# A change to a kernel

A Trainium2 kernel in raw Bass. Each change is traced through the code before it is run; then its result is given, and at the end why.

## The inputs

From the reference program:

~~~python
kernel_name = 'mk_gnn_preln_d4_gnn_r32_db1a64'
~~~

The reference program's inputs, by name, type and shape:

~~~text
x: float32 [3125, 256]
src: int32 [53125]
dst: int32 [53125]
edge_attr_3: float32 [53125, 3]
edge_type_3: int32 [53125]
edge_weight: float32 [53125]
node_type_4: int32 [3125]
L0_gnn_W: float32 [256, 256]
L0_gnn_b: float32 [256]
L0_gnn_W1: float32 [256, 256]
L0_gnn_b1: float32 [256]
L0_gnn_W2: float32 [256, 256]
L0_gnn_b2: float32 [256]
L1_gnn_W: float32 [256, 256]
L1_gnn_b: float32 [256]
L2_gnn_W_Q: float32 [3, 4, 8, 32, 32]
L2_gnn_W_K: float32 [3, 4, 8, 32, 32]
L2_gnn_W_V: float32 [3, 4, 8, 32, 32]
L2_gnn_W_E: float32 [3, 3, 8, 32, 32]
L2_gnn_mu: float32 [3, 8, 3]
L2_gnn_Wo: float32 [3, 256, 256]
L2_gnn_bo: float32 [3, 256]
L2_gnn_ln1_g: float32 [3, 256]
L2_gnn_ln1_b: float32 [3, 256]
L2_gnn_ln2_g: float32 [3, 256]
L2_gnn_ln2_b: float32 [3, 256]
L2_gnn_w1: float32 [3, 256, 1024]
L2_gnn_b1: float32 [3, 1024]
L2_gnn_w2: float32 [3, 1024, 256]
L2_gnn_b2: float32 [3, 256]
L2_gnn_out_g: float32 [256]
L2_gnn_out_b: float32 [256]
L3_gnn_W: float32 [256, 256]
L3_gnn_a_src: float32 [8, 32]
L3_gnn_a_dst: float32 [8, 32]
L3_gnn_edge_W: float32 [256, 3]
L3_gnn_edge_b: float32 [256]
L3_gnn_bias: float32 [256]
~~~

## The kernel

This version passes the check below. Parts that the changes do not touch are left out, as marked.

~~~python
import concourse.bass as bass
from concourse import mybir
from contextlib import ExitStack
F32 = mybir.dt.float32
I32 = mybir.dt.int32
U8 = mybir.dt.uint8
ALU = mybir.AluOpType
ACT = mybir.ActivationFunctionType
AX = mybir.AxisListType
P = 128
N = 3125
NB = 25
NP = NB * P
D = 256
H = 8
HD = D // H
HC = HD + 1
VC = H * HC
# ... lines 19 to 25 left out
KT = 4
# ... lines 27 to 30 left out
WT = 16
WP, WQ, WG = WT // 2, WT // 4, NT // WT
# ... lines 33 to 36 left out
FAR = 1.0e30
SRC, DST = 0, 1
assert NPR % (2 * GP) == 0 and NB % U == 0 and T % 22 == 0 and NT % WT == 0 and NT % 4 == 0 and CH <= P
def wait(eng, sem, value):
    if isinstance(value, int) and value <= 0:
        return
    eng.wait_ge(sem, value)
    if not isinstance(value, int):
        eng.nop(nofuse=True)
# ... lines 46 to 49 left out
def spread(ap, axis, count):
    shape = list(ap.shape)
    shape.insert(axis, count)
    return ap.unsqueeze(axis).broadcast_to(shape)
# ... lines 54 to 58 left out
class Stage:
# ... lines 60 to 71 left out
    def sb(self, name, shape, dt=F32):
        return self.stack.enter_context(self.nc.sbuf_tensor(f"{self.name}_{name}", shape, dt))
    def ps(self, name, shape, dt=F32):
        return self.stack.enter_context(self.nc.psum_tensor(f"{self.name}_{name}", shape, dt))
# ... lines 76 to 114 left out
def load_edges(nc, c, a):
    with Stage(nc, "edges") as st:
# ... lines 117 to 124 left out
        total = st.ps("total", [P, NB + 1])
        flips = [st.ps(f"flips{s}", [P, 512]) for s in range(2)]
        product = [st.ps(f"product{s}", [P, 512]) for s in range(2)]
# ... lines 128 to 255 left out
def source_degrees(nc, c):
# ... lines 257 to 260 left out
    with Stage(nc, "degrees") as st:
        size, size_i, nothing = st.sb("size", [P, NB]), st.sb("size_i", [P, NB], I32), st.sb("nil", [P, NB])
# ... lines 263 to 272 left out
        sums, degree = st.ps("sums", [HI, 512]), st.ps("degree", [P, 512])
        rows = st.ps("rows", [P, 512])
# ... lines 275 to 391 left out
def load_pairs(nc, c, copies):
    with Stage(nc, "meta") as st:
# ... lines 394 to 402 left out
        meta_ps = [st.ps(f"meta_ps{f}", [P, 4, P]) for f in range(4)]
        key_ps, some_ps = st.ps("key_ps", [CH, 4, P]), st.ps("some_ps", [P, 512])
        origin_ps, heads_ps = some_ps[0:CH, 0:4], some_ps[0:H, P:2 * P]
        first_ps, last_ps = st.ps("first_ps", [H, NT]), st.ps("last_ps", [H, NT])
# ... lines 407 to 425 left out
        def _(dve):
# ... lines 427 to 431 left out
            dve.tensor_copy(ends[:, 0, :], c.ident[:, 0:1].broadcast_to([P, H]))
            dve.tensor_copy(ends[:, 1, :], c.ident[:, P - 1:P].broadcast_to([P, H]))
            dve.tensor_scalar(clipped[:, :, :], c.raw[:, :, :, 0], float(NP - 1), None, ALU.min).then_inc(clipped_ready, 1)
            dve.memset(masks[:, :, :, :], -FAR)
# ... lines 436 to 462 left out
            dve.tensor_scalar(masks[:, :, 0, 1:], differ[:, :, 1:], -FAR, None, ALU.mult)
            then(dve.tensor_scalar(masks[:, :, 1, 0:P - 1], differ[:, :, 1:], -FAR, None, ALU.mult))
            then(dve.tensor_tensor(differ[:, :, :], key_t[:, :, :], spread(key_t[:, :, 0], 2, P), ALU.not_equal))
            then(dve.tensor_scalar(masks[:, :, 2, :], differ[:, :, :], -FAR, None, ALU.mult))
            then(dve.tensor_tensor(differ[:, :, :], key_t[:, :, :], spread(key_t[:, :, P - 1], 2, P), ALU.not_equal))
            then(dve.tensor_scalar(masks[:, :, 3, :], differ[:, :, :], -FAR, None, ALU.mult))
# ... lines 469 to 472 left out
            dve.tensor_scalar(c.links[:, 0:2 * NT], apart[:, :, :].rearrange("p t s -> p (t s)"), -FAR, None, ALU.mult)
# ... lines 474 to 574 left out
def linear(nc, c, name, source, weights, columns, finish, after=None):
    with Stage(nc, name) as st:
        here, here_ready = [st.sb(f"here{s}", [P, D]) for s in range(2)], st.sem("here_ready")
        turned = [st.sb(f"turned{s}", [P, 2, P]) for s in range(2)]
        flips = [st.ps(f"flips{s}", [P, 2, P]) for s in range(2)]
        product = [st.ps(f"product{s}", [P, columns]) for s in range(2)]
# ... lines 581 to 631 left out
def two_layers(nc, c, name, source, w1, b1, chunks, func, w2, finish):
    with Stage(nc, name) as st:
# ... lines 634 to 636 left out
        flips = st.ps("flips", [P, 2, P])
        before = [st.ps(f"before{s}", [P, chunks, P]) for s in range(2)]
        product = [st.ps(f"product{s}", [P, D]) for s in range(2)]
# ... lines 640 to 701 left out
def spread_sum(nc, c, name):
    ring, hots, wides = 4, 3, 8
    with Stage(nc, name) as st:
# ... lines 705 to 714 left out
        mixed = [st.ps(f"mixed{s}", [P, 4, 2, P]) for s in range(2)]
        message = [st.ps(f"message{s}", [P, 4, D]) for s in range(2)]
# ... lines 717 to 721 left out
        added = [st.sem(f"added{k}") for k in range(KT)]
# ... lines 723 to 727 left out
        def _(pool):
# ... lines 729 to 732 left out
            for n in range(quads):
                pool.wait_ge(row_ready, n + 1)
                for u in range(4):
                    if u % 2 == 0:
                        pool.wait_ge(delivered, 2 * n + u // 2 + 1)
                    wait(pool, added[u], 16 * n)
                    pool.indirect_dma_start(c.sum_rows[u],
                                            bass.IndirectOffsetOnAxis(ap=row_of[:, 4 * n + u:4 * n + u + 1], axis=0),
                                            rows[n % ring][:, u, :], None, compute_op=ALU.add).then_inc(added[u], 16)
            for k in range(KT):
                pool.wait_ge(added[k], 16 * quads)
        @block.sync
        def _(sp):
            def load_wide(n):
                if n < quads:
# ... lines 748 to 750 left out
                    sp.dma_start(wide[n % wides][:, :, :].rearrange("p t e -> p (t e)"),
                                 own.broadcast_to([P, 4 * P])).then_inc(wide_landed[n % wides], 16)
# ... lines 753 to 817 left out
        def _(act):
            def deliver(n):
                for i in range(2):
                    act.wait_ge(message_ready, 2 * n + i + 1)
                    for k in range(2):
                        wait(act, added[2 * i + k], 16 * (n - ring + 1))
# ... lines 824 to 872 left out
def between_sums(nc, c, name, bias, w1, b1, w2, b2, w):
    CN, held = NB // U, 4
# ... lines 875 to 887 left out
    with Stage(nc, name) as st:
        others = [st.sb(f"other{k}", [P, NB, D])[:, :, :] for k in range(2)]
# ... lines 890 to 897 left out
        flips = [st.ps(f"flips{s}", [P, 512]) for s in range(2)]
        before = [st.ps(f"before{s}", [P, 512]) for s in range(2)]
        product = [st.ps(f"product{s}", [P, 512]) for s in range(held)]
# ... lines 901 to 922 left out
        def _(dve):
# ... lines 924 to 944 left out
            def add_up(t):
                i = drawn[(UP, t)]
                dve.wait_ge(product_ready, i + 1)
                dve.tensor_tensor(part[:, t % 2, :], product[i % held][:, 0:D], b2, ALU.add).then_inc(mid, 1)
# ... lines 949 to 968 left out
            def scale_next(t):
                i = drawn[(NEXT, t)]
                dve.wait_ge(product_ready, i + 1)
                dve.tensor_scalar(c.q[:, t, 0:D], product[i % held][:, 0:D], c.dinv[:, DST, t:t + 1], None, ALU.mult
# ... lines 973 to 1047 left out
        def _(pe):
# ... lines 1049 to 1055 left out
            def work(i):
# ... lines 1057 to 1065 left out
                if kind == NEXT:
                    p = drawn[(NEXT, t)]
                    wait(pe, product_free, p - held + 1)
                    for k in range(2):
                        last = pe.matmul(product[p % held][:, 0:D], turned[i % 3][:, k, :], w[:, k, :], start=k == 0,
                                         stop=k == 1)
                    last.then_inc(product_ready, 1)
            def down(t):
                p = drawn[(UP, t)]
                pe.wait_ge(hidden_ready, t + 1)
                wait(pe, product_free, p - held + 1)
                for j in range(2):
                    last = pe.matmul(product[p % held][:, 0:D], hidden[t % 2][:, j, :], w2[:, j, :], start=j == 0, stop=j == 1)
# ... lines 1079 to 1086 left out
def gather_sum(nc, c, name, table, target, encode, offset):
    ring, hots_held, held, dblock, codes = 8, 3, 4, 4, 6
    with Stage(nc, name) as st:
        rows = [st.sb(f"rows{s}", [P, 4, D]) for s in range(ring)]
        hot = [st.sb(f"hot{s}", [P, 4, P]) for s in range(hots_held)]
        sums = [st.ps(f"sums{s}", [P, 512]) for s in range(held)]
# ... lines 1093 to 1095 left out
        code = [st.sb(f"code{s}", [P, 2, D]) for s in range(codes)]
        code_ps = [st.ps(f"code_ps{s}", [P, 2, D]) for s in range(dblock)]
        landed = [st.sem(f"landed{s}") for s in range(ring)]
        hot_ready, sums_ready, added, cleared, coded, code_ready = (
            st.sem(x) for x in ("hot_ready", "sums_ready", "added", "cleared", "coded", "code_ready"))
        code_stored = [st.sem(f"code_stored{s}") for s in range(codes)]
# ... lines 1102 to 1104 left out
        def _(pool):
            for n in range(NT // 4):
                wait(pool, sums_ready, 2 * (n - ring + 1))
# ... lines 1108 to 1115 left out
        def _(dve):
            def mark(n):
                wait(dve, sums_ready, 2 * (n - hots_held + 1))
                dve.tensor_tensor(hot[n % hots_held][:, :, :], spread(c.count[:, :], 1, 4),
                                  spread(c.local[:, 4 * n:4 * n + 4], 2, P), ALU.is_equal).then_inc(hot_ready, 1)
            def add(j, b):
                wait(dve, sums_ready, j + 1)
                if j:
                    wait(dve, added, j)
# ... lines 1125 to 1127 left out
                dve.tensor_tensor(to, to, sums[j % held][:, 0:D], ALU.add).then_inc(added, 1)
            def shift(j):
                if j < NT // 2:
                    wait(dve, coded, j + 1)
                    wait(dve, code_stored[j % codes], 16 * (j // codes))
                    dve.scalar_tensor_tensor(code[j % codes][:, :, :], code_ps[j % dblock][:, :, :], 0.0,
                                             spread(offset, 1, 2), ALU.max, ALU.add).then_inc(code_ready, 1)
            for n in range(hots_held):
                mark(n)
            dve.tensor_tensor(place[:, :], c.ident[:, 0:FT], c.ident[:, FT:2 * FT], ALU.add).then_inc(spread_out, 1)
            dve.wait_ge(spread_out, 1)
            dve.tensor_tensor(place[:, :], place[:, :], c.ident[:, 2 * FT:3 * FT], ALU.add).then_inc(spread_out, 1)
            dve.wait_ge(spread_out, 2)
            dve.tensor_tensor(place[:, :], place[:, :], c.ident[:, 3 * FT:4 * FT], ALU.add).then_inc(spread_out, 1)
            dve.wait_ge(spread_out, 3)
            dve.tensor_tensor(wide[:, :, :], spread(encode, 1, FT), spread(place[:, :], 2, D), ALU.mult
                              ).then_inc(spread_out, 1)
            dve.memset(target[:, :, :], 0.0).then_inc(cleared, 1)
            shift(0)
            shift(1)
            for n in range(NT // 4):
                if n % 4 == 0:
                    blocks = load_blocks(nc, mybir.EngineType.DVE, c, 2 * n, 8)
                shift(2 * n + 2)
                add(2 * n, blocks[2 * n % 8])
                shift(2 * n + 3)
                add(2 * n + 1, blocks[2 * n % 8 + 1])
                if n + hots_held < NT // 4:
                    mark(n + hots_held)
        @block.tensor
        def _(pe):
            def encoded(j):
                if j < NT // 2:
                    g = 2 * j // FT
                    wait(pe, fields_landed[g % 2], 64 * (g // 2 + 1))
                    wait(pe, code_ready, j - dblock + 1)
                    pe.matmul(code_ps[j % dblock][:, :, :].rearrange("p k d -> p (k d)"), fields[g % 2][:, :],
                              wide[:, 2 * j % FT:2 * j % FT + 2, :].rearrange("p t d -> p (t d)"), start=True, stop=True
                              ).then_inc(coded, 1)
            def total(j):
                n = j // 2
                wait(pe, hot_ready, n + 1)
                wait(pe, landed[n % ring], 64 * (n // ring + 1))
                wait(pe, added, j - held + 1)
                for k in range(2):
                    u = j % 2 * 2 + k
                    last = pe.matmul(sums[j % held][:, 0:D], hot[n % hots_held][:, u, :], rows[n % ring][:, u, :],
                                     start=k == 0, stop=k == 1)
                last.then_inc(sums_ready, 1)
            pe.wait_ge(spread_out, 4)
            for j in range(dblock - 1):
                encoded(j)
            for j in range(NT // 2):
                encoded(j + dblock - 1)
                total(j)
        @block.sync
        def _(sp):
            def load_fields(g):
                own = slice(g * FT, min((g + 1) * FT, NT))
                if g * FT < NT:
                    wait(sp, coded, (g - 1) * FT // 2)
                    for f in range(4):
                        sp.dma_start(fields[g % 2][f * FT:f * FT + own.stop - own.start, :], c.field_rows[f, own, :]
                                     ).then_inc(fields_landed[g % 2], 16)
            load_fields(0)
            load_fields(1)
            for j in range(NT // 2):
                sp.wait_ge(code_ready, j + 1)
                sp.dma_start(c.code_rows[:, 2 * j:2 * j + 2, :], code[j % codes][:, :, :]).then_inc(code_stored[j % codes], 16)
                if j % (FT // 2) == FT // 2 - 1:
                    load_fields(j // (FT // 2) + 2)
            for s in range(codes):
                sp.wait_ge(code_stored[s], 16 * len(range(s, NT // 2, codes)))
def fetch(nc, name, copies):
    with Stage(nc, name) as st:
        landed = st.sem("landed")
        block = st.block()
        @block.sync
        def _(sp):
            for to, source in copies:
                sp.dma_start(to, source).then_inc(landed, 16)
            sp.wait_ge(landed, 16 * len(copies))
def attend(nc, c, name, table, width, values, typed, spare=()):
    index_of = c.typed_index if typed else c.index[:, :]
    held, codes = 3, 4
    with Stage(nc, name) as st:
        ring = RQ if typed else 11
        rows = list(spare) + [st.sb(f"rows{s}", [P, 4, width])[:, :, :] for s in range(ring - len(spare))]
        turn8 = [st.sb(f"turn8_{k}", [P, WT * P], U8) for k in range(2)]
        hot8 = [st.sb(f"hot8_{k}", [P, WT * P], U8) for k in range(2)]
        pens = [st.sb(f"pens{k}", [P, 4, P]) for k in range(2)]
        first_hot = [st.sb(f"first_hot{k}", [H, P]) for k in range(2)]
        turned = [st.sb(f"turned{k}", [P, 4, P]) for k in range(2)]
        hot = [st.sb(f"hot{k}", [P, 4, P]) for k in range(2)]
        weighted = st.sb("weighted", [P, WT, VC])
        prods = [st.sb(f"prods{k}", [P, 4, D]) for k in range(2)]
        score = st.sb("score", [P, WT, H])
        climb, most, raised, zz = (st.sb(x, [P, P]) for x in ("climb", "most", "raised", "zz"))
        ends = st.sb("ends", [P, WT, 2])
        up = [st.sb(f"up{k}", [H, 2 * WT]) for k in range(2)]
        tops = st.sb("tops", [H, 2 * WT])
        gap, fall, diag = st.sb("gap", [H, 1]), st.sb("fall", [H, 1]), st.sb("diag", [H, H])
        pick, other = st.sb("pick", [P, 2, WT]), st.sb("other", [P, 2])
        query = [st.ps(f"query{k}", [P, 4, D]) for k in range(2)]
        sums = [st.ps(f"sums{k}", [P, VC]) for k in range(held)]
        small = st.ps("small", [P, 512])
        flat_ps, below_ps = small[:, 0:P], small[:, P:2 * P]
# ... lines 1235 to 1240 stand in the diff
            summed, joined = st.sem("summed"), st.sem("joined")
        landed = [st.sem(f"landed{s}") for s in range(ring)]
        turn_landed, hot_landed, pens_landed = (
# ... lines 1244 to 1254 stand in the diff
            return ap.rearrange("p (h d) -> p h d", h=H)
        @block.gpsimd
        def _(pool):
            for n in range(WG * WQ):
                wait(pool, weighted_ready, n - ring + 1)
                for u in range(4):
                    t = n * 4 + u
                    pool.indirect_dma_start(rows[n % ring][:, u, :], None, table,
                                            bass.IndirectOffsetOnAxis(ap=index_of[:, t:t + 1], axis=0)
                                            ).then_inc(landed[n % ring], 16)
            for s in range(ring):
                pool.wait_ge(landed[s], 64 * len(range(s, WG * WQ, ring)))
        @block.sync
        def _(sp):
            def load_turn(n):
                wait(sp, turned_ready, (n - 1) * WQ)
                sp.dma_start(turn8[n % 2][:, :], c.turned_rows[:, n * WT * P:(n + 1) * WT * P]
                             ).then_inc(turn_landed[n % 2], 16)
            def load_hot(n):
                wait(sp, hot_ready, (n - 1) * WQ)
                sp.dma_start(hot8[n % 2][:, :], c.hot_rows[:, n * WT * P:(n + 1) * WT * P]
                             ).then_inc(hot_landed[n % 2], 16)
            def load_pens(n):
                wait(sp, zz_ready, n - 1)
                wait(sp, shrink_ready, n - 2)
                own = c.mask_rows[n * WT:(n + 1) * WT, 0:4 * P]
                sp.dma_start(pens[n % 2][:, :, :].rearrange("p k e -> p (k e)"), spread(own, 1, H)
                             ).then_inc(pens_landed[n % 2], 16)
                sp.dma_start(first_hot[n % 2][:, :], c.mask_rows[n * WT:n * WT + 1, 4 * P:5 * P].broadcast_to([H, P])
                             ).then_inc(pens_landed[n % 2], 16)
            def load_codes(n):
                if not typed:
                    for q in range(n * WQ, (n + 1) * WQ):
                        wait(sp, multiplied, q - codes + 1)
                        sp.dma_start(code[q % codes][:, :, :], c.code_rows[:, 4 * q:4 * q + 4, :]
                                     ).then_inc(code_landed[q % codes], 16)
            load_turn(0)
            for n in range(WG):
                load_codes(n)
                if n + 1 < WG:
                    load_turn(n + 1)
                load_pens(n)
                load_hot(n)
        @block.vector
        def _(dve):
            def product(n, q):
                quad = n * WQ + q
                wait(dve, query_ready, quad + 1)
                if typed:
                    wait(dve, landed[quad % ring], 64 * (quad // ring + 1))
                    other = rows[quad % ring][:, :, 0:D]
                else:
                    wait(dve, code_landed[quad % codes], 16 * (quad // codes + 1))
                    other = code[quad % codes][:, :, :]
                dve.tensor_tensor(prods[q % 2][:, :, :], query[q % 2][:, :, :], other, ALU.mult).then_inc(multiplied, 1)
            def reduce(n, q):
                quad = n * WQ + q
                wait(dve, multiplied, quad + 1)
                own = score[:, 4 * q:4 * q + 4, :]
                last = dve.tensor_reduce(own.rearrange("p k h -> p (k h)"),
                                         prods[q % 2][:, :, :].rearrange("p k (h d) -> p (k h) d", h=H), AX.X, ALU.add)
                if typed:
                    if q == WQ - 1:
                        last.then_inc(score_ready, 1)
                else:
                    last.then_inc(summed, 1)
            def join(n, q):
                if not typed:
                    quad = n * WQ + q
                    own = score[:, 4 * q:4 * q + 4, :]
                    wait(dve, landed[quad % ring], 64 * (quad // ring + 1))
                    wait(dve, summed, quad + 1)
                    dve.tensor_tensor(own, own, rows[quad % ring][:, :, D:D + H], ALU.add).then_inc(joined, 1)
                    if q == WQ - 1:
                        wait(dve, joined, quad + 1)
                        flat = score[:, :, :].rearrange("p u h -> p (u h)")
                        dve.scalar_tensor_tensor(flat, flat, 0.2, flat, ALU.mult, ALU.max).then_inc(score_ready, 1)
            def add(m, j, b):
                wait(dve, sums_ready, m * WP + j + 1)
                wait(dve, added, m * WP + j)
                if j == 0:
                    wait(dve, rescaled, m)
                dve.tensor_tensor(at(c.acc, b), at(c.acc, b), sums[(m * WP + j) % held][:, :], ALU.add
                                  ).then_inc(added, 1)
            def scan_up(m):
                wait(dve, flat_ready, m + 1)
                wait(dve, pens_landed[m % 2], 32 * (m // 2 + 1))
                dve.tensor_tensor_scan(climb[:, :], pens[m % 2][:, 0, :], flat_ps, -FAR, ALU.add, ALU.max
                                       ).then_inc(scanned, 1)
            def scan_down(m):
                wait(dve, scanned, 2 * m + 1)
                dve.tensor_tensor_scan(most[:, ::-1], pens[m % 2][:, 1, ::-1], climb[:, ::-1], -FAR, ALU.add, ALU.max
                                       ).then_inc(scanned, 1)
            def spread_ends(m):
                wait(dve, scanned, 2 * m + 2)
                dve.tensor_tensor(ends[:, :, :], spread(c.each[:, :], 2, 2), spread(most[:, 0::P - 1], 1, WT), ALU.mult
                                  ).then_inc(ends_ready, 1)
            def chain_up(m):
                wait(dve, seq_ready, m + 1)
                start = up[(m - 1) % 2][:, 2 * WT - 1:2 * WT] if m else -FAR
                dve.tensor_tensor_scan(up[m % 2][:, :], c.links[:, m * 2 * WT:(m + 1) * 2 * WT], seq_ps, start,
                                       ALU.add, ALU.max).then_inc(chained, 1)
            def chain_down(m):
                wait(dve, chained, 2 * m + 1)
                links = c.links[:, m * 2 * WT + 1:(m + 1) * 2 * WT + 1]
                dve.tensor_tensor_scan(tops[:, ::-1], links[:, ::-1], up[m % 2][:, ::-1], -FAR, ALU.add, ALU.max
                                       ).then_inc(chained, 1)
            def grow(m):
                if m:
                    start = up[(m - 1) % 2][:, 2 * WT - 1:2 * WT]
                    wait(dve, chained, 2 * m + 2)
                    dve.scalar_tensor_tensor(gap[:, :], tops[:, 0:1], start, start, ALU.max, ALU.subtract
                                             ).then_inc(gap_ready, 1)
            def pick_own(m):
                wait(dve, tops_ready, m + 1)
                dve.tensor_tensor(pick[:, :, :], tops_ps.rearrange("p (u s) -> p s u", s=2), spread(c.each[:, :], 1, 2),
                                  ALU.mult).then_inc(picked, 1)
            def join_own(m):
                wait(dve, picked, 2 * m + 1)
                dve.tensor_reduce(other[:, :], pick[:, :, :], AX.X, ALU.add).then_inc(picked, 1)
            def reach_first(m):
                wait(dve, picked, 2 * m + 2)
                dve.scalar_tensor_tensor(raised[:, :], pens[m % 2][:, 2, :], other[:, 0:1], most[:, :], ALU.add, ALU.max
                                         ).then_inc(reached, 1)
            def reach_last(m):
                wait(dve, reached, 2 * m + 1)
                dve.scalar_tensor_tensor(raised[:, :], pens[m % 2][:, 3, :], other[:, 1:2], raised[:, :], ALU.add,
                                         ALU.max).then_inc(reached, 1)
            def lower(m):
                wait(dve, reached, 2 * m + 2)
                wait(dve, below_ready, m)
                dve.tensor_tensor(zz[:, :], flat_ps, raised[:, :], ALU.subtract).then_inc(zz_ready, 1)
            def spread_fall(m):
                if m:
                    wait(dve, fall_ready, m)
                    dve.scalar_tensor_tensor(diag[:, :], c.ident[0:H, 0:H], fall[:, :], c.ident[0:H, 0:H], ALU.mult,
                                             ALU.subtract).then_inc(diag_ready, 1)
            def weigh(m, q):
                quad = m * WQ + q
                wait(dve, prob_ready, m + 1)
# ... lines 1395 to 1401 stand in the diff
                    wait(dve, shrink_ready, m)
                    wait(dve, added, m * WP)
                    dve.scalar_tensor_tensor(heads(at(c.acc, b)), spread(shrink_ps, 2, HC), 1.0, heads(at(c.acc, b)),
                                             ALU.add, ALU.mult).then_inc(rescaled, 1)
            dve.memset(c.acc[:, :, :], 0.0)
            for n in range(WG + 1):
                m = n - 1
                more, chain, tail = n < WG, m >= 0, m >= 1
                if chain:
                    blocks = load_blocks(nc, mybir.EngineType.DVE, c, max(m - 1, 0) * WP, 2 * WP if tail else WP)
                    before, now = blocks[0:WP], blocks[-WP:]
                if more:
                    product(n, 0)
                if chain:
                    scan_up(m)
                if tail:
                    add(m - 1, 3, before[3])
                if chain:
                    scan_down(m)
                if more:
                    reduce(n, 0)
                if chain:
                    spread_ends(m)
                if tail:
                    add(m - 1, 4, before[4])
                if more:
                    join(n, 0)
                    product(n, 1)
                if chain:
                    chain_up(m)
                if tail:
                    add(m - 1, 5, before[5])
                if chain:
                    chain_down(m)
                if more:
                    reduce(n, 1)
                if chain:
                    grow(m)
                if tail:
                    add(m - 1, 6, before[6])
                if chain:
                    pick_own(m)
                if more:
                    join(n, 1)
                if chain:
                    join_own(m)
                    reach_first(m)
                    reach_last(m)
                    spread_fall(m)
                    lower(m)
                if more:
                    product(n, 2)
                if tail:
                    add(m - 1, 7, before[7])
                if chain:
                    weigh(m, 0)
                    rescale(m, now[0])
                if more:
                    reduce(n, 2)
                if chain:
                    weigh(m, 1)
                    add(m, 0, now[0])
                if more:
                    product(n, 3)
                    join(n, 2)
                if chain:
                    weigh(m, 2)
                    add(m, 1, now[1])
                if more:
                    reduce(n, 3)
                    join(n, 3)
                if chain:
                    weigh(m, 3)
                    add(m, 2, now[2])
            for j in range(3, WP):
                add(WG - 1, j, now[j])
        @block.scalar
        def _(act):
            def turn(n, q):
                quad = n * WQ + q
                if n < WG:
                    wait(act, turn_landed[n % 2], 16 * (n // 2 + 1))
                    wait(act, query_ready, quad - 1)
                    act.activation(turned[quad % 2][:, :, :].rearrange("p u e -> p (u e)"),
                                   turn8[n % 2][:, q * 4 * P:(q + 1) * 4 * P], ACT.Copy).then_inc(turned_ready, 1)
            def widen(m, q):
                quad = m * WQ + q
                if 0 <= m < WG:
                    wait(act, hot_landed[m % 2], 16 * (m // 2 + 1))
                    wait(act, sums_ready, (quad - 1) * 2)
                    act.activation(hot[quad % 2][:, :, :].rearrange("p u e -> p (u e)"),
                                   hot8[m % 2][:, q * 4 * P:(q + 1) * 4 * P], ACT.Copy).then_inc(hot_ready, 1)
            def drop(m):
                if m >= 1:
                    wait(act, gap_ready, m)
                    act.activation(fall[:, :], gap[:, :], ACT.Exp, scale=c.linked[:, m:m + 1]).then_inc(fall_ready, 1)
            def soften(m):
# ... lines 1499 to 1506 stand in the diff
                m = n - 1
                widen(m, 1)
                turn(n + 1, 0)
                drop(m)
                turn(n + 1, 1)
                soften(m)
                widen(m, 2)
                turn(n + 1, 2)
                widen(m, 3)
                turn(n + 1, 3)
                widen(n, 0)
        @block.tensor
        def _(pe):
            def ask(n, q, b):
                quad = n * WQ + q
                wait(pe, turned_ready, quad + 1)
                wait(pe, multiplied, quad - 1)
                for u in range(4):
                    last = pe.matmul(query[q % 2][:, u, :], turned[quad % 2][:, u, :], at(c.q, b[2 * q + u // 2]),
                                     start=True, stop=True)
                last.then_inc(query_ready, 1)
            def total(m, j):
# ... lines 1529 to 1534 stand in the diff
                        last = pe.matmul(sums[(m * WP + j) % held][:, :], hot[quad % 2][:, j % 2 * 2 + k, :],
                                         weighted[:, 2 * j + k, :], start=k == 0, stop=k == 1)
                    last.then_inc(sums_ready, 1)
# ... lines 1538 to 1544 stand in the diff
            def sequence(m):
                wait(pe, ends_ready, m + 1)
                pe.matmul(seq_ps, c.head[:, :], ends[:, :, :].rearrange("p u s -> p (u s)"), start=True, stop=True
                          ).then_inc(seq_ready, 1)
            def expand(m):
                wait(pe, chained, 2 * m + 2)
                pe.matmul(tops_ps, c.heads[:, :], tops[:, :], start=True, stop=True).then_inc(tops_ready, 1)
            def unflatten(m):
                wait(pe, zz_ready, m + 1)
                if m:
                    wait(pe, diag_ready, m)
                    pe.matmul(shrink_ps, first_hot[m % 2][:, :], diag[:, :], start=True, stop=True
                              ).then_inc(shrink_ready, 1)
                pe.transpose(below_ps, zz[:, :], c.ident[:, :]).then_inc(below_ready, 1)
            near = load_blocks(nc, mybir.EngineType.PE, c, 0, WP)
            ask(0, 0, near)
            ask(0, 1, near)
            for n in range(WG + 1):
                m = n - 1
                more, ahead, chain = n < WG, n + 1 < WG, m >= 0
                if more:
                    blocks = load_blocks(nc, mybir.EngineType.PE, c, n * WP, 2 * WP if ahead else WP)
                    now, near = blocks[0:WP], blocks[WP:]
                total(m - 1, 6)
                if chain:
                    sequence(m)
                total(m - 1, 7)
                if more:
                    ask(n, 2, now)
                if chain:
                    expand(m)
                if more:
                    ask(n, 3, now)
                if chain:
                    unflatten(m)
                total(m, 0)
                total(m, 1)
                if ahead:
                    ask(n + 1, 0, near)
                total(m, 2)
                total(m, 3)
                if ahead:
                    ask(n + 1, 1, near)
                if more:
                    flatten(n)
                total(m, 4)
                total(m, 5)
            for j in range(6, WP):
                total(WG - 1, j)
class Buffers:
    pass
def matrix(w):
    return w.rearrange("(k p) n -> p k n", p=P)
def row(v, n):
    return v.rearrange("(a n) -> a n", a=1)[:, :].broadcast_to([P, n])
def layer0(nc, c, a):
    with Stage(nc, "L0") as st:
        w1, w2, next_w = (st.sb(x, [P, 2, D]) for x in ("w1", "w2", "next_w"))
        b, b2 = st.sb("b", [P, D]), st.sb("b2", [P, D])
        b1 = st.sb("b1", [P, 2])
        c.blanked = st.sem("blanked")
        with ExitStack() as prep:
            def psb(name, shape, dt=F32):
                return prep.enter_context(nc.sbuf_tensor(name, shape, dt))
            c.ones, c.blank = psb("ones", [P, P]), c.acc.rearrange("p b v -> p (b v)")[:, 0:NB * D]
            c.block, c.raw = psb("block", [P, NPR]), psb("raw", [CH, 2, PAIR, EF])
            c.pack, c.first = psb("pack", [P, T, EF]), psb("first", [P, NB + 1])
            c.start_i, c.before = psb("start_i", [P, NPR], I32), psb("before", [P, NB + 1])
            constants(nc, c)
            load_edges(nc, c, a)
            source_degrees(nc, c)
            load_pairs(nc, c, [(w1[:, :, :], matrix(a["L0_gnn_W1"])), (w2[:, :, :], matrix(a["L0_gnn_W2"])),
                               (next_w[:, :, :], matrix(a["L1_gnn_W"])),
                               (b[:, :], row(a["L0_gnn_b"], D)), (b2[:, :], row(a["L0_gnn_b2"], D)),
                               (b1[:, :], a["L0_gnn_b1"])])
        spread_sum(nc, c, "L0s")
        between_sums(nc, c, "L0m", b[:, :], w1, b1, w2, b2[:, :], next_w)
def layer1(nc, c, a):
    with Stage(nc, "L1") as st:
        b = st.sb("b", [P, D])
        encode, offset = st.sb("encode", [P, D]), st.sb("offset", [P, D])
        fetch(nc, "L1w", [(b[:, :], row(a["L1_gnn_b"], D)),
                          (encode[3 * FT:4 * FT, :], a["L3_gnn_edge_b"].rearrange("(a n) -> a n", a=1).broadcast_to([FT, D])),
                          (offset[:, :], row(a["L3_gnn_a_dst"].rearrange("h d -> (h d)"), D))] +
              [(encode[f * FT:(f + 1) * FT, :], a["L3_gnn_edge_W"][f:f + 1, :].broadcast_to([FT, D])) for f in range(3)])
        gather_sum(nc, c, "L1s", c.rows256, c.acc, encode[:, :], offset[:, :])
        opening(nc, c, a, b[:, :])
def opening(nc, c, a, bias):
    CN = NB // U
    kinds, types = a["L2_gnn_W_E"].shape[1], a["L2_gnn_W_Q"].shape[1]
    parts, lots, ring = 2 + kinds, (range(0, 3), range(3, 6), range(6, H)), 6
    with Stage(nc, "open") as st:
        kind_i, kind = st.sb("kind_i", [P, NB], I32), st.sb("kind", [P, NB])
        weights = st.sb("weights", [P, H, parts, HD])
        wk, wk_t = st.sb("wk", [P, H, HD]), st.sb("wk_t", [HD, H, P])
        we, scale = st.sb("we", [HD, H, kinds, HD]), st.sb("scale", [HD, H, kinds])
        stats = st.sb("stats", [P, U, 6])
        mean, gap, shift = (st.sb(x, [P, 2, U]) for x in ("mean", "gap", "shift"))
        var = st.sb("var", [P, U])
        here = [st.sb(f"here{s}", [P, H, types, HD]) for s in range(2)]
        turned = [st.sb(f"turned{s}", [P, 4, P]) for s in range(3)]
        key_rows = [st.sb(f"key_rows{s}", [P, kinds, D]) for s in range(2)]
        value_rows = [st.sb(f"value_rows{s}", [P, D]) for s in range(2)]
        flips = [st.ps(f"flips{s}", [P, 4, P]) for s in range(2)]
        draft = [st.ps(f"draft{s}", [P, 512]) for s in range(ring)]
        done, scaled, x_ready, safe, rooted, shifted, normed = (
            st.sem(x) for x in ("done", "scaled", "x_ready", "safe", "rooted", "shifted", "normed"))
        cleared, kind_landed, mask_ready = (st.sem(x) for x in ("cleared", "kind_landed", "mask_ready"))
        fold_landed, scaled_ready, wk_flipped, wk_turned, folded, weights_ready = (
            st.sem(x) for x in ("fold_landed", "scaled_ready", "wk_flipped", "wk_turned", "folded", "weights_ready"))
        pool_split, dve_split, act_split, flipped, turned_ready, draft_ready, values_ready, rows_ready, kept = (
            st.sem(x) for x in ("pool_split", "dve_split", "act_split", "flipped", "turned_ready", "draft_ready",
                                "values_ready", "rows_ready", "kept"))
        parked = [st.sem(f"parked{g}") for g in range(CN)]
        stored = [st.sem(f"stored{s}") for s in range(2)]
        fold_copies, puts = 3 * types + kinds + 1, 1 + kinds
        block = st.block()
        full = N // P * P
        table = c.kv_rows.rearrange("(y n) w -> n y w", y=kinds)
        kept_blocks, parked_blocks = (x.rearrange("(b p) d -> p b d", p=P) for x in (c.kept_rows, c.parked))
        def own(g):
            return slice(g * U, (g + 1) * U)
        def headed(t):
            return c.h[:, t, :].rearrange("p (h d) -> p h d", h=H)
        @block.sync
        def _(sp):
            def put(t):
                sp.wait_ge(values_ready, 3 * t + 3)
# ... lines 1673 to 1689 left out
            sp.dma_start(scale[:, :, :].rearrange("p h y -> p (h y)"),
                         a["L2_gnn_mu"][0:1, :, :].rearrange("a h y -> a (h y)").broadcast_to([HD, H * kinds])
# ... lines 1692 to 1894 left out
def dense(nc, c, a, l, mask):
# ... lines 1896 to 1915 left out
    with Stage(nc, f"L2d{l}") as st:
# ... lines 1917 to 1924 left out
        flips = [st.ps(f"flips{s}", [P, 4, P]) for s in range(2)]
        before = [st.ps(f"before{s}", [P, 4, P]) for s in range(2)]
        product = [st.ps(f"product{s}", [P, 512]) for s in range(2)]
        draft = [st.ps(f"draft{s}", [P, 512]) for s in range(2)]
# ... lines 1929 to 1958 left out
        def _(sp):
# ... lines 1960 to 1979 left out
            sp.dma_start(scale[:, :, :].rearrange("p h y -> p (h y)"),
                         a["L2_gnn_mu"][l + 1:l + 2, :, :].rearrange("a h y -> a (h y)").broadcast_to(
# ... lines 1982 to 2273 left out
def closing(nc, c, a, l):
# ... lines 2275 to 2291 left out
    with Stage(nc, f"L2d{l}") as st:
# ... lines 2293 to 2303 left out
        flips = [st.ps(f"flips{s}", [P, 512]) for s in range(2)]
        before = [st.ps(f"before{s}", [P, 4, P]) for s in range(2)]
        product = [st.ps(f"product{s}", [P, 512]) for s in range(2)]
        last_ps = [st.ps(f"last_ps{s}", [P, 512]) for s in range(2)]
# ... lines 2308 to 2661 left out
        def sb(name, shape, dt=F32):
            return ctx.enter_context(nc.sbuf_tensor(name, shape, dt))
# ... lines 2664 to 2721 left out
~~~

## The check

Each version is built for the chip and then run in the instruction-level simulator with its race detector on. The run must end, and the outputs must be finite and agree with the reference within bounds. A version can fail by a data race, a semaphore race, a deadlock, NaN or inf, wrong values, a read of memory that it has not written, or a refusal by the build. The simulator fills memory that was never written with NaN and refuses most reads of bytes that still belong to an earlier tile.

## Change 1, to the kernel above

~~~diff
--- before.py
+++ after.py
@@ -1235,6 +1235,7 @@
         seq_ps = small[0:H, 2 * P:2 * P + 2 * WT]
         tops_ps = small[:, 2 * P + 32:2 * P + 32 + 2 * WT]
         shrink_ps = small[:, 2 * P + 64:2 * P + 64 + H]
+        prob_ps = small[:, 3 * P:4 * P]
         if not typed:
             code = [st.sb(f"code{k}", [P, 4, D]) for k in range(codes)]
             code_landed = [st.sem(f"code_landed{k}") for k in range(codes)]
@@ -1244,11 +1245,11 @@
             [st.sem(f"{x}_landed{k}") for k in range(2)] for x in ("turn", "hot", "pens"))
         (turned_ready, hot_ready, query_ready, multiplied, score_ready, flat_ready, scanned, ends_ready, seq_ready,
          chained, gap_ready, fall_ready, tops_ready, picked, reached, zz_ready, diag_ready, below_ready, shrink_ready,
-         prob_ready, weighted_ready, sums_ready, added, rescaled) = (
+         prob_ready, share_ready, weighted_ready, sums_ready, added, rescaled) = (
             st.sem(x) for x in (
                 "turned_ready", "hot_ready", "query_ready", "multiplied", "score_ready", "flat_ready", "scanned",
                 "ends_ready", "seq_ready", "chained", "gap_ready", "fall_ready", "tops_ready", "picked", "reached",
-                "zz_ready", "diag_ready", "below_ready", "shrink_ready", "prob_ready", "weighted_ready", "sums_ready",
+                "zz_ready", "diag_ready", "below_ready", "shrink_ready", "prob_ready", "share_ready", "weighted_ready", "sums_ready",
                 "added", "rescaled"))
         block = st.block()
         def heads(ap):
@@ -1395,7 +1396,8 @@
                 dve.tensor_tensor(
                     weighted[:, 4 * q:4 * q + 4, :].rearrange("p k (h d) -> p k h d", h=H)[:, :, :, 0:HD],
                     rows[quad % ring][:, :, values:values + D].rearrange("p k (h d) -> p k h d", h=H),
-                    weighted[:, 4 * q:4 * q + 4, HD::HC].unsqueeze(3).broadcast_to([P, 4, H, HD]), ALU.mult
+                    prob_ps[:, 4 * q * H:4 * (q + 1) * H].rearrange("p (k h) -> p k h", h=H).unsqueeze(3).broadcast_to(
+                        [P, 4, H, HD]), ALU.mult
                 ).then_inc(weighted_ready, 1)
             def rescale(m, b):
                 if m:
@@ -1499,8 +1501,9 @@
                 if m >= 0:
                     wait(act, below_ready, m + 1)
                     wait(act, sums_ready, m * WP)
+                    act.activation(prob_ps, below_ps, ACT.Exp).then_inc(prob_ready, 1)
                     act.activation(weighted[:, :, HD::HC], below_ps.rearrange("p (u h) -> p u h", h=H), ACT.Exp
-                                   ).then_inc(prob_ready, 1)
+                                   ).then_inc(share_ready, 1)
             for q in range(WQ):
                 turn(0, q)
             for n in range(WG + 1):
@@ -1529,6 +1532,7 @@
                 if m >= 0:
                     quad = m * WQ + j // 2
                     wait(pe, weighted_ready, quad + 1)
+                    wait(pe, share_ready, m + 1)
                     wait(pe, hot_ready, quad + 1)
                     wait(pe, added, m * WP + j - held + 1)
                     for k in range(2):
@@ -1538,7 +1542,7 @@
             def flatten(n):
                 wait(pe, score_ready, n + 1)
                 wait(pe, zz_ready, n)
-                wait(pe, prob_ready, n)
+                wait(pe, share_ready, n)
                 wait(pe, rescaled, n - 1)
                 pe.transpose(flat_ps, score[:, :, :].rearrange("p u h -> p (u h)"), c.ident[:, :]
                              ).then_inc(flat_ready, 1)
~~~

### Trace

1. The diff, hunk by hunk.
   - Hunk 1 names `prob_ps = small[:, 3 * P:4 * P]`, columns 384 to 511 of the PSUM tensor `small`.
   - Hunk 2 adds the semaphore `share_ready` in both the name tuple and the string tuple.
   - Hunk 3 makes `weigh` read the probabilities from `prob_ps` instead of from `weighted[..., HD::HC]`.
   - Hunk 4 makes `soften` issue two Exp activations. The first writes `prob_ps` and increments `prob_ready`. The second writes the share columns of `weighted` and increments `share_ready`.
   - Hunk 5 adds `wait(pe, share_ready, m + 1)` to `total`.
   - Hunk 6 replaces `prob_ready` by `share_ready` in `flatten`.

2. Space and layout of `small`. It is `[P, 512]` fp32, 2048 bytes per partition, which is exactly one bank. `flat_ps` has columns 0 to 127 and `below_ps` 128 to 255. `seq_ps` has 256 to 287, `tops_ps` 288 to 319 and `shrink_ps` 320 to 327. `prob_ps` at 384 to 511 overlaps none of them. No bytes are added. All six views lie in one bank, and `prob_ps`, `flat_ps` and `below_ps` span all 128 partitions.

3. Semaphore tuples. `share_ready` stands after `prob_ready` on both sides, so the names still match the strings. Each has one incrementing instruction per m, on the scalar engine alone, so a wait for m + 1 can be met only by trip m. No ambiguity arises.

4. Operand legality. The activation writes fp32 to PSUM, which ScalarE may do. `weigh` takes `rows` from SBUF and `prob_ps` from PSUM, so there is one PSUM tensor input on VectorE. The slice `4 * q * H:4 * (q + 1) * H` is 32 columns: q = 0 gives 0 to 31, q = 3 gives 96 to 127. It becomes [P, 4, 8] and broadcasts to [P, 4, 8, 32], the same shape as the old operand. Nothing here gives the build a reason to refuse.

5. Values. Column u * 8 + h of `below_ps` goes to the same column of `prob_ps`. `weigh` at q reads k = 0..3, which are u = 4q + k. The old operand, `weighted[:, 4q + k, HD::HC]`, held the same exponential. The numbers agree.

6. Does `total` read share columns before they exist? The matmul reads `weighted[:, 2 * j + k, :]`, including the columns at `HD::HC`. For m = 0 it waits for `share_ready` >= 1, incremented by the second activation. That closes the read after write. The write after read for the next m is held by `wait(act, sums_ready, m * WP)`, still in front of both activations.

7. Can trip m + 1 overwrite `prob_ps` before `weigh(m, 3)` has read it? `soften(m + 1)` waits for `sums_ready` at (m + 1) * WP, 8 for m = 0. The eighth total needs `weighted_ready` >= 4, the increment of `weigh(0, 3)`. The same bytes are therefore ordered.

8. The bytes are ordered, but is the bank? The Trainium skill's PSUM page says that two different engines on the same bank and 32-partition quadrant at once raise PSUM_COLLISION. ScalarE read against VectorE read is included, and it happens even for disjoint columns. So each pair of accesses to `small` by two different engines needs an order.

9. DVE went past `wait(dve, prob_ready, m + 1)` in `weigh(m, 0)` before `rescale` read `shrink_ps`. `flatten` waited for `prob_ready` and for `rescaled`, though it writes neither `below_ps` nor `shrink_ps`. Those waits order only the bank. `weigh` itself did not touch `small`.

10. Now the two activations, with m = 0 in iteration n = 1. ACT passes `wait(act, below_ready, 1)`. Activation one reads `below_ps`, writes `prob_ps` and raises `prob_ready` to 1. Activation two follows directly on the same queue and reads the 128 columns of `below_ps`. DVE has issued `lower(0)` and `product(1, 2)`, whose query comes from `ask(1, 2, now)`, placed on PE before `unflatten(0)`. It then stands at `weigh(0, 0)`.
    - `weigh(0, 0)` waits for `prob_ready` >= 1 and the landed rows, on the lines printed. Some lines between the head of `weigh` and its `tensor_tensor` are not printed in full, but the diff adds no wait on `share_ready` there; only PE has one.
    - Hence VectorE reads `prob_ps` in bank `small` with nothing ordering it against ScalarE's read of `below_ps` in that bank. The release comes from the instruction just before activation two, so the two start at nearly the same moment. The same happens for every later m.

11. Is there a write in such a pair too? `flatten(n)` on PE writes `flat_ps` in the same bank. Take n = 1, m = 0. Its waits are `score_ready` >= 2, `zz_ready` >= 1, `share_ready` >= 1 and `rescaled` >= 0, the last skipped. PE has passed `total(0, 3)`, which needs `weighted_ready` >= 2, so `weigh(0, 1)` is complete.
    - The DVE order is `weigh(m, 2)`, `add(m, 1)`, `reduce(n, 3)`, `join(n, 3)`, `weigh(m, 3)`. `score_ready` reaches 2 at `reduce(1, 3)` when typed, or at `join(1, 3)` otherwise.
    - `weigh(0, 3)` comes after that increment and reads `prob_ps[:, 96:128]`. `flatten(1)` waits for no `weighted_ready` of 4; the `total(m, 6)` that needs it is in the next PE iteration. The transpose write and the VectorE read of one bank are unordered.
    - A middle trip, n = 5 and m = 4, has the same shape: `flatten(5)` waits for `rescaled` >= 4, and that increment comes from `rescale(4)`, before `weigh(4, 3)`. In the last iteration, n = WG, there is no `flatten`, so only the pair of step 10 remains.

12. Could `weigh(m, 2)` also meet `flatten`? It is issued before `reduce(n, 3)` on the strict FIFO of VectorE, ahead of the instruction that raises `score_ready`. Step 11 therefore rests on q = 3 alone.

13. `unflatten(m + 1)` writes `below_ps` and waits for `zz_ready` of m + 2, from `lower(m + 1)`, later on DVE than `weigh(m, 3)`. `flatten(m + 1)` was held by `share_ready` m + 1, so activation two is finished too. This closes at `wait(pe, zz_ready, m + 1)`.

14. Deadlock. `share_ready` depends on `soften(m)` alone, which needs `below_ready` and the sums of m - 1. `total(m, 0)` comes after `unflatten(m)` on PE, so no cycle appears.

15. Weighing. Values, shapes, space and semaphores hold. Two unordered pairs on the bank of `small` remain: ScalarE read against VectorE read, released at the same instant in each trip, and the TensorE transpose write in `flatten(n)` against `weigh(n - 1, 3)`. The second needs no read-against-read rule to be a conflict. The forecast is a failure by a PSUM bank conflict, reported as a data race, before any output is compared.

Verdict before the run: it fails with a data race (chance of passing: 7 in 100).

### Result

The version failed with a data race.

~~~text
PsumBankConflict: PSUM bank conflict (core 0): DVE READ(L2a0_small) and the earlier Activation READ(L2a0_small) both use PSUM bank 7, partitions 0-31, and nothing orders them: the earlier instruction is Activation instruction #1343 and engine DVE is only synchronized with Activation instructions through #1342.
Prior Instruction I-33270 : ACT Activation out=[dt.float32@L2a0_weighted_set+32:[[4224, 128], [33, 128]]] in=[dt.float32@L2a0_small_set+128:[[512, 128], [1, 128]], 0, 1, 0] func=ActivationFunctionType.Exp  update:S[L2a0_share_ready]++1
Current Instruction I-28605 : DVE TensorTensor wait:S[L2a0_prob_ready]>=1 out=[dt.float32@L2a0_weighted_set:[[4224, 128], [33, 32], [1, 32]]] in=[dt.float32@hold_set+256:[[6400, 128], [512, 4], [1, 256]], dt.float32@L2a0_small_set+384:[[512, 128], [1, 32], [0, 32]]] op=AluOpType.mult  update:S[L2a0_weighted_ready]++1
~~~

## Trying a fix

Step 10 found it: Activation #1343 (I-33270) is activation two, and I-28605 in `weigh` waits only for `prob_ready`, reaching #1342, in bank 7. `weigh` must also wait for `share_ready`. Step 11's pair needs `flatten(n)` to wait for `weighted_ready` at n * WQ.

~~~diff
--- before.py
+++ after.py
@@ -1394,4 +1394,5 @@
                 quad = m * WQ + q
                 wait(dve, prob_ready, m + 1)
+                wait(dve, share_ready, m + 1)
                 dve.tensor_tensor(
                     weighted[:, 4 * q:4 * q + 4, :].rearrange("p k (h d) -> p k h d", h=H)[:, :, :, 0:HD],
@@ -1544,4 +1545,5 @@
                 wait(pe, zz_ready, n)
                 wait(pe, share_ready, n)
+                wait(pe, weighted_ready, n * WQ)
                 wait(pe, rescaled, n - 1)
                 pe.transpose(flat_ps, score[:, :, :].rearrange("p u h -> p (u h)"), c.ident[:, :]
~~~

`weigh` now follows both activations, and `flatten(n)` follows `weigh(n - 1, 3)`. The new risk is a cycle. `soften(m)` needs no `weigh` of m, and `weigh(n - 1, 3)` sits behind `add(m, 1)` and `join(n, 3)`, which need only `total(m, 1)` and `ask(n, 3)`, both issued on PE before `flatten(n)`. No cycle closes, and `sequence`, `expand` and `unflatten` wait for later DVE work. A pass is likely. Chance of passing: 92 in 100.

The patched version passed the check.

The pass confirms that the two waits together satisfy the check; neither hunk was run alone, and the patched version was not run on a chip. The fault is cured. Given up are the overlap of activation two with `weigh` and that of `flatten(n)` with `weigh(n - 1, 3)`. The forecast's "need only" is false: `join(n, 3)` also needs `summed` and `landed` when not typed, and `add(m, 1)` needs `added`.

## Why change 1 failed

The rule agrees with the PSUM page of the Trainium skill: two engines on one bank and quadrant need an order, even for two reads of disjoint columns. Before the change `weigh` read SBUF, and `rescale` reached `small` only after the single activation. A run on a chip could go wrong too: the page measured ScalarE read with VectorE read raising `PSUM_COLLISION`, with mostly wrong data for the readers when they overlap.

The trace in hindsight. Step 10 decided it, naming the very pair in the message. It has two false statements. "`prob_ready` >= 1 and the landed rows": `weigh` has only `wait(dve, prob_ready, m + 1)`; the `landed` waits are in `product` (typed) and `join` (not typed). "are not printed in full": the diff hunk prints everything from the `tensor_tensor` on, directly after that wait, so no line is missing.

Step 15's "Two unordered pairs", like step 11's "only the pair of step 10 remains", misses a third: for m >= 1 `rescale(m)` reads `shrink_ps` in `small` after waits on `prob_ready`, `shrink_ready` and `added` of m * WP, none of which covers activation two. In the patched version it follows `weigh(m, 0)` on VectorE, and so the new wait for `share_ready`. None of these changes the finding.

The numbers in steps 7 and 11 recount correctly. The second fault, `flatten(n)` against `weigh(n - 1, 3)`, follows from the code, but no run reported that pair; the patched version orders it by the wait for `weighted_ready`. The first result settles that the checker counts read against read.

To carry over. When an operand moves into a PSUM bank already in use, list every access by other engines to that bank in the same quadrants, reads included, and check that a wait orders each of them before or after the new access. A semaphore raised by the first of two instructions does not order the second.
